# A change to a kernel

A Trainium2 kernel in raw Bass. Each change is traced through the code before it is run; then its result is given, and at the end why.

## The inputs

From the reference program:

~~~python
kernel_name = 'mk_gnn_preln_d2_gnn_r8_34df1c'
~~~

The reference program's inputs, by name, type and shape:

~~~text
x: float32 [12500, 128]
src: int32 [200000]
dst: int32 [200000]
edge_attr_128: float32 [200000, 128]
edge_weight1: float32 [200000, 1]
L0_gnn_eps: float32 [1]
L0_gnn_W1: float32 [128, 128]
L0_gnn_b1: float32 [128]
L0_gnn_W2: float32 [128, 128]
L0_gnn_b2: float32 [128]
L1_gnn_gamma: float32 [128]
L1_gnn_beta: float32 [128]
L1_gnn_Wt: float32 [256, 128]
L1_gnn_bt: float32 [128]
L1_gnn_Wq: float32 [128, 128]
L1_gnn_bq: float32 [128]
L1_gnn_Wk: float32 [128, 128]
L1_gnn_bk: float32 [128]
L1_gnn_Wv: float32 [128, 128]
L1_gnn_bv: float32 [128]
~~~

## The kernel

This version passes the check below. Parts that the changes do not touch are left out, as marked.

~~~python
from contextlib import ExitStack
import numpy as np
import concourse.bass as bass
from concourse import mybir
from concourse.alu_op_type import AluOpType as ALU
F32 = mybir.dt.float32
I32 = mybir.dt.int32
BF16 = mybir.dt.bfloat16
ACT = mybir.ActivationFunctionType
AX = mybir.AxisListType
P = 128
D = 128
N = 12500
E = 200000
WIN = 40
SUB = 2
BLOCK = P * SUB
BPC = 8
CHUNK = BPC * BLOCK
COLS = BPC * SUB
NCH = -(-E // CHUNK)
NBLK = NCH * BPC
QUADS = COLS // 4
CW = BPC * WIN
# ... lines 25 to 27 left out
TILES = -(-(N + WIN) // P)
NP = TILES * P
PARTS = 4
WIDE = 96
QSPAN = SPAN - WIN + WIDE
# ... lines 33 to 37 left out
PB = 112
KB = NBLK // PB
# ... lines 40 to 46 left out
MT = 2
MW = MT * P
STEPS = 7
assert (NCH - MID_PEEL) % 4 == 2 and 2 ** STEPS >= NCH and NCH * P == NP and NP >= MW
assert TILES % (2 * GT) == 0 and NBLK % PB == 0 and NCH % 4 == 2 and HALF <= 512
def wait(eng, sem, value):
    if isinstance(value, int) and value <= 0:
        return
    eng.wait_ge(sem, value)
# ... lines 56 to 62 left out
def engine_loop(eng, start, end):
    return eng.bass.Fori(start, end, engines=[eng.engine], hint_back_edge=True, head_slot={eng.engine: 0})
class Chunk:
    def __init__(self, base, n):
        self.j, self.k = n % 2, n % 4
        self.c = n if base is None else 4 * base + n
        self.h = n // 2 if base is None else 2 * base + n // 2
        self.g = n // 4 if base is None else base + n // 4
        self.last = base is None and n == NCH - 1
        self.at = n if base is None else None
        self.base, self.n = base, n
        self.two_before = (n - 2) % 4, (n - 2) // 4 + 1 if base is None else base + (n - 2) // 4 + 1
# ... lines 75 to 84 left out
def over_stages(eng, step, deep=4, peel=PEEL, ahead=0):
    def at(base, n):
        step(*(Chunk(base, n - k) if base is not None or 0 <= n - k < NCH else None for k in range(-ahead, deep)))
# ... lines 88 to 96 left out
def build_gnn(nc, a):
    with ExitStack() as ctx:
        def sb(name, shape, dt=F32):
            return ctx.enter_context(nc.sbuf_tensor(name, shape, dt))
# ... lines 101 to 103 left out
        qk = nc.dram_tensor("qk_cols", [D, NW], F32, kind="Internal").ap()
        ck = nc.dram_tensor("qk_bias_cols", [1, NW], F32, kind="Internal").ap()
        fades = nc.dram_tensor("fades", [2, SPAN], F32, kind="Internal").ap()
        first = nc.dram_tensor("first_starts", [1, NBLK + NCH], F32, kind="Internal").ap()
        g = {
            "acc": sb("acc", [P, NW]),
            "ident": sb("ident", [P, P]),
            "ones": sb("ones", [P, P]),
            "iota": sb("iota", [P, WIN]),
# ... lines 113 to 120 stand in the diff
            "pos": sb("pos", [1, NCH], I32),
            "idx0": sb("idx0", [P, COLS], I32),
            "rows_init": sb("rows_init", [33, 1]),
            "ln_eps": sb("ln_eps", [P, 1]),
# ... lines 125 to 130 stand in the diff
        with nc.sbuf_tensor("rows", [33, NW], F32) as rows:
            g["rows"] = rows
            attention_sweeps(nc, a, g, arow, qk, ck, fades, first, res, span)
class Stage:
    def __init__(self, nc, ctx, name):
        self.nc, self.ctx, self.name, self.sems = nc, ctx, name, []
    def sb(self, name, shape, dt=F32):
        return self.ctx.enter_context(self.nc.sbuf_tensor(f"{self.name}_{name}", shape, dt))
    def two(self, name, shape, dt=F32):
# ... lines 140 to 153 left out
        at = 0
# ... lines 155 to 161 left out
def head(nc, a, g, first, qk, ck, raw0, raw1, idx, weights):
    with ExitStack() as ctx:
        st = Stage(nc, ctx, "head")
        iota_i = st.sb("iota_i", [P, WIN], I32)
        tiles_i = st.sb("tiles_i", [1, NCH], I32)
# ... lines 167 to 171 left out
        by_block = st.sb("by_block", [PB, KB, BLOCK], I32)
        by_edge = st.sb("by_edge", [P, NBLK, SUB], I32)
        low, high = st.sb("low_p", [PB, KB]), st.sb("high_p", [PB, KB])
        low_row, high_row, wide = (st.sb(x, [1, NBLK]) for x in ("low_row", "high_row", "wide"))
        chunk_low, latest = st.sb("chunk_low", [1, NCH]), st.sb("latest", [1, NCH])
        steps_i, steps = st.sb("steps_i", [1, NCH], I32), st.sb("steps", [1, NCH])
# ... lines 178 to 192 left out
        def _(sp):
# ... lines 194 to 196 left out
            sp.dma_start(by_edge[:, :, :], a["dst_cols"].rearrange("p (b s) -> p b s", s=SUB)).then_inc(dst_in, 16)
# ... lines 198 to 210 left out
        def _(gp):
            gp.memset(g["ident"][:, :], 0.0).then_inc(zeroed, 1)
            gp.iota(iota_i[:, :], pattern=[[1, WIN]], base=0, channel_multiplier=0).then_inc(iota_ready, 1)
            gp.iota(tiles_i[:, :], pattern=[[P, NCH]], base=0, channel_multiplier=0).then_inc(iota_ready, 1)
            gp.iota(steps_i[:, :], pattern=[[MW, NCH]], base=0, channel_multiplier=0).then_inc(steps_ready, 1)
            gp.wait_ge(zeroed, 1)
            gp.affine_select(out=g["ident"][:, :], in_=g["ident"][:, :], compare_op=ALU.not_equal, fill=1.0,
                             base=0, pattern=[[-1, P]], channel_multiplier=1).then_inc(identity_ready, 1)
# ... lines 219 to 224 left out
        def _(act):
            act.wait_ge(ones_ready, 1)
            act.activation(g["acc"][:, :], g["ones"][:, 0:1].to_broadcast([P, NW]), ACT.Copy, scale=0.0).then_inc(acc_ready, 1)
            act.wait_ge(acc_ready, 1)
        @block.vector
        def _(v):
            v.memset(zero[:, :], 0.0).then_inc(zero_ready, 1)
            v.memset(g["ones"][:, :], 1.0).then_inc(ones_ready, 1)
# ... lines 233 to 240 left out
            v.tensor_scalar(g["eps1"][:, :], g["eps1"][:, :], 1.0, None, ALU.add).then_inc(float_ready, 1)
# ... lines 242 to 255 left out
            v.tensor_scalar(latest[:, :], chunk_low[:, :], float(SPAN - WIN), None, ALU.add).then_inc(latest_ready, 1)
            v.tensor_copy(start[0:1, NBLK:NBLK + NCH], chunk_low[:, :]).then_inc(start_ready, 1)
            v.wait_ge(latest_ready, 1)
            v.tensor_tensor(by_chunk(start[0:1, 0:NBLK]), by_chunk(low_row[:, :]),
                            latest[:, :].unsqueeze(2).to_broadcast([1, NCH, BPC]), ALU.min).then_inc(start_ready, 1)
            v.wait_ge(start_ready, 2)
            v.tensor_tensor(wide[:, :], high_row[:, :], start[0:1, 0:NBLK], ALU.subtract).then_inc(tables_ready, 1)
# ... lines 263 to 265 left out
            v.tensor_scalar(ahead[0:1, 0:NCH - 1], lows[0:1, 1:NCH], float(-MW), 0.0, ALU.add, ALU.max).then_inc(judged, 1)
# ... lines 267 to 281 left out
            v.tensor_tensor(g["spots"][0][:, :], lag[STEPS % 2][:, at:], steps[:, :], ALU.add).then_inc(lagged, 1)
            v.tensor_reduce(three[0:1, 0:1], falls[0:1, 0:NCH - 1], AX.X, ALU.max).then_inc(judged, 1)
            v.wait_ge(tables_ready, 3)
            v.tensor_scalar(three[0:1, 1:2], widest[:, :], float(1 - WIN), None, ALU.add).then_inc(judged, 1)
            v.wait_ge(lagged, STEPS + 2)
            v.tensor_scalar(three[0:1, 2:3], g["spots"][0][0:1, NCH - 1:NCH], -1.0, float(NP - MW),
                            ALU.mult, ALU.add).then_inc(judged, 1)
# ... lines 289 to 291 left out
            v.tensor_scalar(again[:, :], reach[:, :], 0.0, float(WIN), ALU.is_gt, ALU.mult).then_inc(judged, 1)
            v.wait_ge(judged, 12)
            v.tensor_tensor(g["span"][0:1, 0:1], widest[:, :], again[:, :], ALU.add).then_inc(judged, 1)
# ... lines 295 to 299 left out
        def _(pe):
            pe.wait_ge(identity_ready, 1)
            def turn(column, out, ready, turned):
                pe.wait_ge(ready, 1)
                for k in range(KB):
                    at = 512 * (k // 4) + PB * (k % 4)
                    mm = pe.matmul(out[0:1, at:at + PB], column[:, k:k + 1], g["ident"][0:PB, 0:PB], start=True, stop=True)
                mm.then_inc(turned, 1)
            turn(low, low_ps, low_ready, low_turned)
            turn(high, high_ps, high_ready, high_turned)
def next_windows(v, g, w, capped, bank):
    half = NBLK // 2
# ... lines 312 to 314 left out
    v.tensor_copy(g["base"][:, :], capped[:, :]).then_inc(w["tables"], 1)
    v.tensor_tensor(g["offset"][:, :].rearrange("p (c b) -> p c b", b=BPC),
                    capped[:, 0:NBLK].rearrange("p (c b) -> p c b", b=BPC),
                    capped[:, NBLK:NBLK + NCH].unsqueeze(2).to_broadcast([1, NCH, BPC]),
                    ALU.subtract).then_inc(w["tables"], 1)
    v.tensor_scalar(g["start"][:, :], g["start"][:, :], float(WIN), None, ALU.add).then_inc(w["tables"], 1)
    v.wait_ge(w["spread"], 2)
    for k in range(2):
        v.tensor_tensor(g["rel"][:, k * half:(k + 1) * half, :], g["dst"][:, k * half:(k + 1) * half, :],
                        bank[k][:, 0:half].unsqueeze(2).to_broadcast([P, half, SUB]),
# ... lines 325 to 328 left out
def spread_starts(pe, g, w, capped, bank):
    half = NBLK // 2
    pe.wait_ge(w["capped"], 1)
    for k in range(2):
        pe.matmul(bank[k][:, 0:half], g["ones"][0:1, :], capped[:, k * half:(k + 1) * half],
                  start=True, stop=True).then_inc(w["spread"], 1)
    pe.wait_ge(w["tables"], 7)
def spot(eng, reg, g, c):
    eng.load([reg], g["pos"][0:1, bass.ds(c, 1)])
    return eng.snap(reg, min_val=0, max_val=NP - MW)
def onehot_op(v, g, out, c, op=ALU.is_equal):
    rel = g["rel"][:, bass.ds(c * BPC, BPC), :].rearrange("p b s -> p (b s)")
    return v.tensor_tensor(out[:, :, :], g["iota"][:, :].unsqueeze(1).to_broadcast([P, COLS, WIN]),
                           rel.unsqueeze(2).to_broadcast([P, COLS, WIN]), op)
def load_bases(eng, regs, g, c):
    eng.load(regs, g["base"][0:1, bass.ds(c * BPC, BPC)])
def load_span(eng, reg, g, c):
    eng.load([reg], g["base"][0:1, bass.ds(NBLK + c, 1)])
def load_offsets(eng, regs, g, c):
    eng.load(regs, g["offset"][0:1, bass.ds(c * BPC, BPC)])
def window(eng, reg):
    return eng.snap(reg, min_val=0, max_val=N)
def inside(eng, reg):
    return eng.snap(reg, min_val=0, max_val=SPAN - WIN)
def moment_buffers(st, g, name, tiles=MT):
# ... lines 354 to 364 left out
def deviation(act, m, s, c, g, tiles=MT):
# ... lines 366 to 374 left out
def hold(gp, g, held, c):
    wait(gp, held, c)
    gp.tensor_tensor(g["spare"][0:1, 0:1], g["ones"][0:1, 0:1], g["ones"][0:1, 0:1], ALU.mult).then_inc(held, 1)
def gather_chunk(gp, idx, rows, out, done, op=ALU.bypass, cols=range(COLS)):
    for k in cols:
        gp.indirect_dma_start(out=out[:, k, :], out_offset=None, in_=rows[:, :], compute_op=op,
                              in_offset=bass.IndirectOffsetOnAxis(ap=idx[:, k:k + 1], axis=0)).then_inc(done, 16)
def gin_sweeps(nc, a, g, h0, first, res, arow, qk, ck):
    with ExitStack() as ctx:
        st = Stage(nc, ctx, "gin")
        W = {k: st.sb("w_" + k, [P, D]) for k in ("W1", "W2", "Wt", "Wq", "WkT", "b2", "bt")}
        col = {k: st.sb("c_" + k, [P, 1]) for k in ("b1", "bq", "bk", "gamma", "beta")}
        raw0, raw1 = st.sb("raw0", [P, COLS, D]), st.sb("raw1", [P, AHEAD, D])
        idx = [st.sb(f"idx{k}", [P, COLS], I32) for k in range(4)]
# ... lines 389 to 393 left out
        span = nc.values_load(g["span"][0:1, 0:1], min_val=0, max_val=N + WIN)
        hs = [st.sb(f"hs{k}", [P, COLS, D]) for k in range(4)]
        xg, hg = ([st.sb(f"{x}{u}", [P, GT, D]) for u in range(4)] for x in ("xg", "hg"))
        h0n, zT = st.sb("n_h0", [P, MT, D]), st.sb("n_zT", [P, MW])
        mg = [moment_buffers(st, g, f"mg{u}", GT) for u in range(2)]
        mr, m0 = moment_buffers(st, g, "mr", COLS), moment_buffers(st, g, "m0")
        hot = st.two("hot", [P, COLS, WIN])
        x, r, A = st.two("x", [P, MT, D]), st.two("r", [P, MT, D]), st.two("A", [P, MT, D])
        u, hT, q = st.sb("n_u", [P, MW]), st.sb("n_hT", [P, MW]), st.sb("n_q", [P, MW])
        y, x1, h2, hn = (st.sb("n_" + k, [P, MT, D]) for k in ("y", "x1", "h2", "hn"))
# ... lines 404 to 408 left out
        t_ps, a_ps = ta_bank[:, 0:MW], ta_bank[:, MW:2 * MW]
        q_ps, k_ps, c_ps = qk_bank[:, 0:MW], qk_bank[:, MW:2 * MW], c_bank[0:1, 0:MW]
        z_ps = c_bank[:, MW:2 * MW]
        bank = [qk_bank, c_bank]
        capped = hs[3][0:1, :, :].rearrange("p k d -> p (k d)")[:, 0:NBLK + NCH]
        w = {"capped": st.sem("w_capped"), "tables": st.sem("w_tables"), "spread": st.sem("w_spread")}
        held, lists_again = st.sem("held"), st.sem("lists_again")
        idx_in, gathered = ([st.sem(f"{k}_{n}") for n in range(4)] for k in ("idx_in", "gathered"))
        x_in, r_out, a_out, q_out = st.sem2("x_in"), st.sem2("r_out"), st.sem2("a_out"), st.sem2("q_out")
        hot_ready, sums_ready, added = st.sem("hot_ready"), st.sem("sums_ready"), st.sem("added")
# ... lines 419 to 422 left out
        names = ("h0n", "z_ps", "zT", "u_ps", "u_sb", "y_ps", "y_sb", "x1", "h2", "r", "hn", "t_ps", "hT", "a_ps", "a_sb",
# ... lines 424 to 445 left out
        rows_at = lambda rows, at: rows[bass.ds(at, MW), :].rearrange("(t p) d -> p t d", p=P)
        with nc.Fori(0, span + 1, WIN):
            with nc.Block() as block:
                @block.sync
                def _(sp):
# ... lines 451 to 453 left out
                    def first_lists():
                        for m in range(NCH - 4, NCH):
                            sp.wait_ge(gathered[m % 4], landed(Chunk(None, m)))
                        for n in range(1, 5):
                            sp.dma_start(idx[n % 4][:, :], src[n]).then_inc(lists_again, 16)
                    def step(a1, f, p0, p1, p2, r4, a5):
                        if a1 and (a1.at is None or a1.at > 4):
                            wait(sp, gathered[a1.k], landed(Chunk(a1.base, a1.n - 4)))
                            sp.dma_start(idx[a1.k][:, :], src[bass.ds(a1.c, 1)].rearrange("a p k -> p (a k)")).then_inc(idx_in[a1.k], 16)
# ... lines 463 to 469 left out
                        if f and f.at is not None and f.at < len(groups):
                            for G in groups[f.at]:
                                node_rows(G)
                        if a5:
# ... lines 474 to 480 left out
                            sp.dma_start(qk[:, bass.ds(at, MW)], kq[m.j][:, :]).then_inc(q_out[m.j], 16)
                            wait(sp, s["c_sb"], m.c + 1)
                            sp.dma_start(ck[:, bass.ds(at, MW)], cq[m.j][:, :]).then_inc(q_out[m.j], 16)
# ... lines 484 to 498 left out
                def _(gp):
                    def step(f, bk, p1, p2, r4, a5):
                        if f and f.at != 0:
# ... lines 502 to 509 left out
                            gather_chunk(gp, idx[f.k], a["x"] if f.at is not None and f.at < RAW else h0, hs[f.k], gathered[f.k],
# ... lines 511 to 513 left out
                def _(pe):
                    spread_starts(pe, g, w, capped, bank)
                    def add_rows(bk):
                        c, j = bk.c, bk.j
                        wait(pe, gathered[bk.k], landed(bk))
                        if bk.at is not None and bk.at < RAW:
                            pe.wait_ge(rows_normed, COLS * (bk.at + 1))
                        wait(pe, hot_ready, c + 1)
                        wait(pe, added, (c - 1) * BPC)
                        for b in range(BPC):
                            for k in range(b * SUB, (b + 1) * SUB):
                                mm = pe.matmul(sums[j][:, b * WIN:(b + 1) * WIN], hs[bk.k][:, k, :], hot[j][:, k, :],
                                               start=(k % SUB == 0), stop=(k % SUB == SUB - 1))
                        mm.then_inc(sums_ready, 1)
                    def first_product(m):
                        at = spot(pe, u_reg, g, m.c)
                        wait(pe, added, (m.c + 1) * BPC)
                        wait(pe, s["u_sb"], m.c)
                        pe.matmul(u_ps, W["W1"][:, :], g["acc"][:, bass.ds(at, MW)], start=True, stop=False)
                        wait(pe, s["zT"], m.c + 1)
                        pe.matmul(u_ps, W["W1"][:, :], zT[:, :], start=False, stop=True).then_inc(s["u_ps"], 1)
                    def turn_own(m):
                        wait(pe, s["h0n"], (m.c + 1) * MT)
                        wait(pe, s["zT"], m.c)
                        for t in range(MT):
                            mm = pe.transpose(z_ps[:, t * P:(t + 1) * P], h0n[:, t, :], g["ident"][:, :])
                        mm.then_inc(s["z_ps"], 1)
                    def second_product(m):
                        wait(pe, s["u_sb"], m.c + 1)
                        wait(pe, s["y_sb"], m.c)
                        for t in range(MT):
                            mm = pe.matmul(y_ps[:, t * P:(t + 1) * P], u[:, t * P:(t + 1) * P], W["W2"][:, :],
                                           start=True, stop=True)
                        mm.then_inc(s["y_ps"], 1)
                    def turn(m):
                        wait(pe, s["hn"], (m.c + 1) * MT)
                        wait(pe, s["hT"], m.c)
                        for t in range(MT):
                            mm = pe.transpose(t_ps[:, t * P:(t + 1) * P], hn[:, t, :], g["ident"][:, :])
                        mm.then_inc(s["t_ps"], 1)
                    def by_source(m):
                        wait(pe, s["hT"], m.c + 1)
                        wait(pe, s["a_sb"], m.c)
                        for t in range(MT):
                            mm = pe.matmul(a_ps[:, t * P:(t + 1) * P], hT[:, t * P:(t + 1) * P], W["Wt"][:, :],
                                           start=True, stop=True)
                        mm.then_inc(s["a_ps"], 1)
# ... lines 561 to 581 left out
                def _(act):
# ... lines 583 to 602 left out
                    def norm0(m):
                        wait(act, s0["shift"], m.c + 1)
                        wait(act, s["z_ps"], m.c)
                        for t in range(MT):
# ... lines 607 to 616 left out
                    def affine(m):
                        wait(act, s["t_ps"], m.c + 1)
                        wait(act, s["q_ps"], m.c)
                        act.activation(hT[:, :], t_ps, ACT.Identity, bias=col["beta"][:, 0:1],
# ... lines 621 to 630 left out
                    def norm1(m):
                        wait(act, s1["shift"], m.c + 1)
                        wait(act, s["r"], m.c)
                        for t in range(MT):
                            act.activation(h2[:, t, :], x1[:, t, :], ACT.Relu, bias=m1["shift"][:, t:t + 1],
                                           scale=m1["rstd"][:, t:t + 1]).then_inc(s["h2"], 1)
                    def norm2(m):
                        wait(act, s2["shift"], m.c + 1)
                        wait(act, s["t_ps"], m.c)
                        for t in range(MT):
                            act.activation(hn[:, t, :], h2[:, t, :], ACT.Identity, bias=m2["shift"][:, t:t + 1],
                                           scale=m2["rstd"][:, t:t + 1]).then_inc(s["hn"], 1)
                    def step(f, bk, p1, p2, r4, a5):
# ... lines 644 to 663 left out
                        if bk and bk.at is not None and bk.at < RAW:
                            edge_rows(bk.at)
                        if f and f.at is not None and f.at < len(groups):
# ... lines 667 to 674 left out
                def _(v):
# ... lines 676 to 683 left out
                    def edge_rows(n):
                        wait(v, gathered[n % 4], landed(Chunk(None, n)))
# ... lines 686 to 688 left out
                    def own(m):
                        wait(v, x_in[m.j], 16 * (m.h + 1))
                        moments(v, [x[m.j][:, k, :] for k in range(MT)], m0, s0, m.c, w["tables"])
                    def residual(m):
                        wait(v, s["y_ps"], m.c + 1)
                        v.tensor_tensor(y[:, :, :], y_ps.rearrange("p (t d) -> p t d", t=MT),
                                        W["b2"][:, :].unsqueeze(1).to_broadcast([P, MT, D]), ALU.add).then_inc(s["y_sb"], 1)
                        wait(v, s["r"], m.c)
                        wait(v, s["y_sb"], m.c + 1)
                        v.scalar_tensor_tensor(out=x1[:, :, :], in0=y[:, :, :], scalar=0.0, in1=x[m.j][:, :, :],
                                               op0=ALU.max, op1=ALU.add).then_inc(s["x1"], 1)
                        wait(v, s["x1"], m.c + 1)
                        moments(v, [x1[:, k, :] for k in range(MT)], m1, s1, m.c, w["tables"])
                    def sources(m):
                        wait(v, a_out[m.j], 16 * m.h)
                        wait(v, s["a_ps"], m.c + 1)
                        v.tensor_tensor(A[m.j][:, :, :], a_ps.rearrange("p (t d) -> p t d", t=MT),
                                        W["bt"][:, :].unsqueeze(1).to_broadcast([P, MT, D]), ALU.add).then_inc(s["a_sb"], 1)
                    def renorm(m):
                        wait(v, s["h2"], (m.c + 1) * MT)
                        moments(v, [h2[:, k, :] for k in range(MT)], m2, s2, m.c, w["tables"])
                        wait(v, r_out[m.j], 16 * m.h)
                        v.tensor_tensor(r[m.j][:, :, :], x1[:, :, :], h2[:, :, :], ALU.add).then_inc(s["r"], 1)
                    def add_sums(bk):
                        load_bases(v, dve_regs, g, bk.c)
                        for b in range(BPC):
                            at = window(v, dve_regs[b])
# ... lines 716 to 719 left out
                            wait(v, added, bk.c * BPC + b)
                            v.tensor_tensor(g["acc"][:, bass.ds(at, WIN)], g["acc"][:, bass.ds(at, WIN)],
                                            sums[bk.j][:, b * WIN:(b + 1) * WIN], ALU.add).then_inc(added, 1)
                    def step(f, bk, p1, p2, r4, a5):
# ... lines 724 to 730 left out
                        if p1:
                            wait(v, s["h2"], p1.c * MT)
# ... lines 733 to 737 left out
                        if bk:
                            wait(v, s["h0n"], bk.c * MT)
                            scales(v, m0, s0, bk.c)
                        if p1:
                            wait(v, s["hn"], p1.c * MT)
                            scales(v, m2, s2, p1.c)
                        if bk and bk.at is not None and bk.at < RAW:
                            edge_rows(bk.at)
                        if f and f.at is not None and f.at < len(groups):
# ... lines 747 to 755 left out
                    v.wait_ge(added, NCH * BPC)
            st.renew()
        return span
def attention_sweeps(nc, a, g, arow, qk, ck, fades, first, res, span):
    with ExitStack() as ctx:
        st = Stage(nc, ctx, "attention")
        acc, rows = g["acc"], g["rows"]
        wgt = st.two("wgt", [P, COLS])
        idx = st.two("idx", [P, COLS], I32)
        t = [st.sb(f"t{k}", [P, COLS, D]) for k in range(4)]
# ... lines 766 to 771 stand in the diff
        qw, cw = st.two("qw", [P, QSPAN]), st.two("cw", [P, SPAN])
        zeros = st.sb("zeros", [1, QSPAN], BF16)
        miss, attn = st.sb("miss", [P, COLS, WIN]), st.sb("attn", [P, COLS])
        biased = st.sb("biased", [P, COLS, WIN])
        masked = st.two("masked", [P, COLS, WIN])
        xm = st.sb("xm", [P, CW])
        bm = st.sb("bm", [2 * WIN, BPC // 2])
        mdiff, fade = st.sb("mdiff", [1, SPAN]), st.two("fade", [P, SPAN])
        e_hot = st.two("e_hot", [P, COLS, WIDE])
        pre_ps, t_ps = st.ps("pre_ps"), st.ps("t_ps")
        sc_ps = st.ps("sc_q", (P, 1024))
        xm_bank, row_bank = st.ps("xm_bank"), st.ps("row_bank")
        sum_ps, tot_ps = st.ps("sum_ps"), st.ps("tot_ps")
        bank = [xm_bank, row_bank]
        end_ps = xm_bank[:, 0:MT * (D + 1)].rearrange("p (t n) -> p t n", t=MT)
        w = {"capped": st.sem("w_capped"), "tables": st.sem("w_tables"), "spread": st.sem("w_spread")}
        held = st.sem("held")
        rr_in, o_out = st.sem2("rr_in"), st.sem2("o_out")
        idx_in, qw_in, fade_in, fade_out = (st.sem2(x) for x in ("idx_in", "qw_in", "fade_in", "fade_out"))
        gathered = [[st.sem(f"gathered_{k}_{q}") for q in range(QUADS)] for k in range(4)]
        ev_in, edge_in = st.sem2("ev_in"), g["edge_in"]
        wgt_in = st.sem2("wgt_in")
# ... lines 794 to 800 stand in the diff
            (nc.sync, "att_sp"), (nc.vector, "att_last"), (nc.vector, "att_mid")))
        rr_reg, o_reg, end_reg = (e.alloc_register(x) for e, x in (
            (nc.sync, "att_rr"), (nc.sync, "att_out"), (nc.scalar, "att_end")))
        block_regs = [nc.vector.alloc_register(f"att_block{b}") for b in range(BPC)]
        pe_regs = [[nc.tensor.alloc_register(f"att_pe{k}_{b}") for b in range(BPC)] for k in range(4)]
        half = COLS // 2
        rows_at = lambda rows, at: rows[bass.ds(at, MW), :].rearrange("(t p) d -> p t d", p=P)
        start_in, cleared, rows_ready = g["start_in"], g["cleared"], g["rows_ready"]
        capped = t[3][0:1, :, :].rearrange("p k d -> p (k d)")[:, 0:NBLK + NCH]
        nc.sync.wait_ge(g["start_out"], 16)
        nc.sync.dma_start(g["start"][:, :], first).then_inc(start_in, 16)
        nc.scalar.activation(rows[:, :], g["ones"][0:33, 0:1].to_broadcast([33, NW]), ACT.Copy,
# ... lines 813 to 819 left out
        for j in range(2):
            nc.vector.memset(e_hot[j][:, :, :], 0.0).then_inc(cleared, 1)
# ... lines 822 to 826 left out
        nc.vector.wait_ge(start_in, 16)
        with nc.Fori(0, span + 1, WIN):
            with nc.Block() as block:
                @block.sync
                def _(sp):
                    def loads(f):
                        c, h, j = f.c, f.h, f.j
                        if f.at == 0:
                            sp.wait_ge(w["tables"], 7)
# ... lines 836 to 843 stand in the diff
                            sp.dma_start(evT[half][:, :],
                                         a["edge_attr_cols"][bass.ds(c, 1), :, half * CHUNK // 2:(half + 1) * CHUNK // 2].rearrange(
# ... lines 846 to 856 stand in the diff
                        wait(sp, fade_out[j], 16 * (h + 1))
                        sp.dma_start(fade[j][:, :], fades[j:j + 1, :].to_broadcast([P, SPAN])).then_inc(fade_in[j], 16)
                    def own_rows(e):
                        at = spot(sp, rr_reg, g, e.c)
                        wait_alone(sp, w["tables"], o_out[e.j], 16 * e.h)
                        sp.dma_start(rr[e.j][:, :, :], rows_at(res, at)).then_inc(rr_in[e.j], 16)
                    def store(e):
                        at = spot(sp, o_reg, g, e.c)
                        wait_alone(sp, w["tables"], o_out[1 - e.j], 16 * (e.h + e.j))
                        wait(sp, s["end_sum"], e.c + 1)
                        sp.dma_start(rows_at(a["out"], at), rr[e.j][:, :, :]).then_inc(o_out[e.j], 16)
                    def step(f, mid, late, last, c4, c5, c6):
# ... lines 869 to 880 left out
                def _(gp):
                    def step(f, bk):
                        if f:
# ... lines 884 to 886 left out
                            wait(gp, s["t_used"], PARTS * (f.c - 3))
                            hold(gp, g, held, f.c)
                            for q in range(QUADS):
                                gather_chunk(gp, g["idx0"] if f.at == 0 else idx[f.j], arow, t[f.k], gathered[f.k][q],
                                             cols=range(4 * q, 4 * q + 4))
                    over_chunks(gp, step)
                @block.tensor
                def _(pe):
                    spread_starts(pe, g, w, capped, bank)
# ... lines 896 to 902 stand in the diff
                        if q % 2 == 0:
                            wait(pe, ev_in[q // 2], 16 * (c + 1))
                        pe.matmul(pre_ps[:, :], w_edge[:, :], evT[q // 2][:, 512 * (q % 2):512 * (q % 2 + 1)],
# ... lines 906 to 912 stand in the diff
                        mm.then_inc(s["t_ps"], 1)
                    def scores(f, q):
                        c, h, j = f.c, f.h, f.j
                        if q == 0:
                            wait(pe, qw_in[j], 32 * (h + 1))
                            wait(pe, s["biased"], BPC * c)
                        for n in range(4 * q, 4 * q + 4):
                            if n % SUB == 0:
                                off = inside(pe, pe_regs[f.k][n // SUB])
                            o = 512 * (n // half) + (n % half) * WIN
                            mm = pe.matmul(sc_ps[:, o:o + WIDE], tT[q % 2][:, (n % 4) * P:(n % 4 + 1) * P],
                                           qw[j][:, bass.ds(off, WIDE)], start=True, stop=True)
                        mm.then_inc(s["sc_q"], 1)
# ... lines 926 to 933 stand in the diff
                        mm.then_inc(s["xm_ps"], 1)
# ... lines 935 to 973 stand in the diff
                        mm.then_inc(s["end_ps"], 1)
                    def step(f, mid, late, last, e):
                        if f:
                            load_offsets(pe, pe_regs[f.k], g, f.c)
                            turn_rows(f, 0)
                        if mid:
                            turn_scores(mid)
                        if f:
# ... lines 982 to 984 left out
                        if mid:
                            spread_maxima(mid)
# ... lines 987 to 995 left out
                            turn_gelu(f, 3)
                            scores(f, 3)
                        if mid:
                            spread_running(mid)
                        if late:
                            sums(late)
                    over_stages(pe, step, 5, 2 * PEEL)
                @block.scalar
# ... lines 1004 to 1011 stand in the diff
                        act.activation(t[f.k][:, 4 * q:4 * q + 4, :].rearrange("p k d -> p (k d)"), t_ps[:, :],
                                       ACT.Copy).then_inc(s["t_sb"], 1)
                    def exps(bk):
                        c, h, j = bk.c, bk.h, bk.j
                        wait(act, s["mdiff"], c + 1)
                        wait(act, fade_out[1 - j], 16 * (h + j))
                        act.activation(fade_row[:, :], mdiff[:, :], ACT.Exp).then_inc(s["fade"], 1)
                        wait(act, s["below"], BPC * (c + 1))
                        wait(act, s["sums_ps"], c - 1)
                        act.activation(e_hot[j][:, :, 0:WIN], masked[j][:, :, :], ACT.Exp).then_inc(s["e_hot"], 1)
                        wait(act, s["fade"], c + 1)
                        wait(act, fade_in[j], 16 * h)
                        wait(act, s["sadded"], c - 1)
                        act.dma_start(fades[j:j + 1, :], fade_row[:, :]).then_inc(fade_out[j], 16)
# ... lines 1026 to 1034 stand in the diff
                        for k in range(MT):
                            act.activation(end_ps[:, k, 0:D], end_ps[:, k, 0:D], ACT.Gelu,
                                           scale=rden[:, k:k + 1]).then_inc(s["end_gelu"], 1)
                    def step(f, mid, late, last, e):
                        if f:
                            gelu(f, 0)
                            gelu(f, 1)
                            copy_t(f, 0)
                            gelu(f, 2)
                            copy_t(f, 1)
                            gelu(f, 3)
                        if e:
                            end_gelu(e)
# ... lines 1048 to 1050 left out
                        if mid:
                            exps(mid)
# ... lines 1053 to 1056 left out
                def _(v):
                    next_windows(v, g, w, capped, bank)
                    by_b = lambda x: x.rearrange("p (b s) n -> p b s n", s=SUB)
                    win3 = lambda x: x.rearrange("p (b n) -> p b n", n=WIN)
# ... lines 1061 to 1063 left out
                    def score(f):
                        c, h, j = f.c, f.h, f.j
                        load_offsets(v, block_regs, g, c)
                        for b in range(BPC):
                            off = inside(v, block_regs[b])
# ... lines 1069 to 1071 left out
                            if b % (BPC // 2) == 0:
                                wait(v, s["sc_q"], QUADS * c + (QUADS // 2 if b == 0 else QUADS))
                            cols, o = slice(b * SUB, (b + 1) * SUB), 512 * (b * SUB // half) + b * SUB % half * WIN
                            v.tensor_tensor(biased[:, cols, :], sc_ps[:, o:o + SUB * WIN].rearrange("p (s n) -> p s n", s=SUB),
                                            cw[j][:, bass.ds(off, WIN)].unsqueeze(1).to_broadcast([P, SUB, WIN]),
                                            ALU.add).then_inc(s["biased"], 1)
                        wait(v, s["miss"], c + 1)
                        wait(v, s["biased"], BPC * (c + 1))
                        v.scalar_tensor_tensor(biased[:, :, :], miss[:, :, :], 0.0, biased[:, :, :],
                                               ALU.is_equal, ALU.mult).then_inc(s["prod"], 1)
                        wait(v, s["prod"], c + 1)
                        v.tensor_reduce(attn[:, :], biased[:, :, :], AX.X, ALU.add).then_inc(s["score"], 1)
                        wait(v, s["score"], c + 1)
                        wait(v, wgt_in[j], 16 * (h + 1))
                        v.tensor_tensor(attn[:, :], attn[:, :], wgt[j][:, :],
                                        ALU.mult).then_inc(s["attn"], 1)
                        wait(v, s["attn"], c + 1)
                        wait(v, s["e_hot"], c - 1)
                        v.scalar_tensor_tensor(masked[j][:, :, :], miss[:, :, :], -FAR,
# ... lines 1091 to 1097 stand in the diff
                        c, h, j = last.c, last.h, last.j
                        load_span(v, last_reg, g, c)
                        at = window(v, last_reg)
# ... lines 1101 to 1109 stand in the diff
                        v.tensor_tensor(nodes, nodes, sum_ps[:, 0:SPAN], ALU.add).then_inc(s["added"], 1)
                        wait(v, s["sfaded"], c + 1)
                        v.tensor_tensor(total, total, tot_ps[32:33, 0:SPAN], ALU.add).then_inc(s["sadded"], 1)
# ... lines 1113 to 1119 stand in the diff
                        c = bk.c
                        load_span(v, mid_reg, g, c)
# ... lines 1122 to 1131 stand in the diff
                            wait(v, s["raised"], BPC * c + b)
                            v.tensor_tensor(some, some, row_bank[0:1, b * WIN:(b + 1) * WIN], ALU.max).then_inc(s["raised"], 1)
                        wait(v, s["raised"], BPC * (c + 1))
                        wait(v, s["fade"], c)
# ... lines 1136 to 1155 stand in the diff
                        v.reciprocal(rden[:, :], den[:, :]).then_inc(s["rden"], 1)
                    def end_sum(e):
                        wait(v, s["end_gelu"], MT * (e.c + 1))
                        wait(v, rr_in[e.j], 16 * (e.h + 1))
                        v.tensor_tensor(rr[e.j][:, :, :], end_ps[:, :, 0:D], rr[e.j][:, :, :], ALU.add).then_inc(s["end_sum"], 1)
                    def step(f, mid, late, last, e):
                        if last:
                            add_sums(last)
                        if f:
# ... lines 1165 to 1179 stand in the diff
                    v.wait_ge(s["kept"], NCH)
            st.renew()
def kernel(x, src, dst, edge_attr_128, edge_weight1, L0_gnn_eps, L0_gnn_W1, L0_gnn_b1, L0_gnn_W2, L0_gnn_b2,
           L1_gnn_gamma, L1_gnn_beta, L1_gnn_Wt, L1_gnn_bt, L1_gnn_Wq, L1_gnn_bq, L1_gnn_Wk, L1_gnn_bk,
           L1_gnn_Wv, L1_gnn_bv):
    import concourse.bacc as bacc
    from concourse.bass_utils import run_bass_kernel_spmd
    pad = NCH * CHUNK - E
    def chunked(v, fill):
        v = np.concatenate([np.asarray(v).reshape(-1), np.full(pad, fill, np.asarray(v).dtype)])
        return v.reshape(NCH, BPC, P, SUB).transpose(0, 2, 1, 3)
    dst_pad = np.concatenate([np.asarray(dst), np.full(pad, N, np.asarray(dst).dtype)])
    cols = lambda v: np.ascontiguousarray(v.transpose(1, 0, 2, 3).reshape(P, NBLK * SUB))
    edges = np.pad(np.asarray(edge_attr_128), ((0, pad), (0, 0))).reshape(NCH, BPC, P, SUB, D)
    arrays = {
# ... lines 1195 to 1197 left out
        "dst_blocks": dst_pad.reshape(NBLK, BLOCK),
# ... lines 1199 to 1214 left out
~~~

## The check

Each version is built for the chip and then run in the instruction-level simulator with its race detector on. The run must end, and the outputs must be finite and agree with the reference within bounds. A version can fail by a data race, a semaphore race, a deadlock, NaN or inf, wrong values, a read of memory that it has not written, or a refusal by the build. The simulator fills memory that was never written with NaN and refuses most reads of bytes that still belong to an earlier tile. The race detector takes semaphore waits and drains, with what follows from them, as order. Queue order serves between TensorE's matmuls and transposes, except in the row-tile case below; on another engine it does not order a compute instruction's write after an earlier compute instruction's read, whatever the distance. It also counts as data races, when nothing orders them, two engines on one PSUM bank and 32-partition quadrant, reads included; two matmuls from different row tiles of one tiling mode into one bank and quadrant; and two Pool instructions in which different Q7 cores both read or both write the same 16 partitions, the cores being counted from each operand's start partition. A wait on an engine's compute instruction covers its earlier compute instructions. Most reads of SBUF or PSUM bytes last written under another tensor's name are refused, padding included.

## Change 1, to the kernel above

~~~diff
--- before.py
+++ after.py
@@ -113,8 +113,6 @@
             "dst": sb("dst", [P, NBLK, SUB]),
             "rel": sb("rel", [P, NBLK, SUB]),
             "start": sb("start", [1, NBLK + NCH]),
-            "base": sb("base", [1, NBLK + NCH], I32),
-            "offset": sb("offset", [1, NBLK], I32),
             "span": sb("span", [1, 1], I32),
             "spots": [sb("spots_first", [1, NCH]), sb("spots_later", [1, NCH])],
             "spot": sb("spot", [1, NCH]),
@@ -125,6 +123,8 @@
             "eps1": sb("eps1", [P, 1]),
             "spare": sb("spare", [1, 1]),
         }
+        places = sb("places", [33, NBLK + NCH], I32)
+        g["base"], g["offset"] = places[0:1, :], places[32:33, 0:NBLK]
         for k in ("weights_in", "spot_ready", "raw0_in", "raw1_in", "start_out", "start_in", "cleared", "rows_ready", "edge_in"):
             g[k] = ctx.enter_context(nc.semaphore(k))
         span = gin_sweeps(nc, a, g, h0, first, res, arow, qk, ck)
@@ -766,6 +766,7 @@
         evT = [st.sb(f"evT{half}", [P, CHUNK // 2]) for half in range(2)]
         w_edge, wv, bv = st.sb("w_edge", [P, D]), st.sb("wv", [P, D + 1]), st.sb("bv", [33, D + 1])
         rr, den, rden = st.two("rr", [P, MT, D]), st.sb("den", [P, MT]), st.sb("rden", [P, MT])
+        pairs = st.sb("pairs", [P, BPC, WIN])
         tc, lines = st.sb("tc", [P, MW]), st.sb("lines", [65, SPAN])
         mnew, own_total, fade_row = lines[0:1, :], lines[32:33, 0:MW], lines[64:65, :]
         tT = st.two("tT", [P, 512])
@@ -794,7 +795,7 @@
         names = ("pre_ps", "tT_sb", "t_ps", "t_sb", "sc_q", "miss", "biased", "prod", "score", "attn", "masked", "xm", "xm_ps",
                  "bm", "bm_ps", "mold", "raised", "mnew_ps", "mdiff", "kept", "fade", "below", "e_hot",
                  "t_used", "sums_ps", "faded", "added", "sfaded", "sadded",
-                 "took", "end_ps", "den", "rden", "end_gelu", "end_sum")
+                 "pairs", "took", "end_ps", "den", "rden", "end_gelu", "end_sum")
         s = {k: st.sem("a_" + k) for k in names}
         src = a["src_chunks"]
         sp_reg, last_reg, mid_reg = (e.alloc_register(x) for e, x in (
@@ -836,8 +837,7 @@
                         load_span(sp, sp_reg, g, c)
                         k, uses = f.two_before
                         if f.at != 0:
-                            for q in range(QUADS):
-                                wait(sp, gathered[k][q], 64 * uses)
+                            wait(sp, gathered[k][QUADS - 1], 64 * uses)
                             sp.dma_start(idx[j][:, :], src[bass.ds(c, 1)].rearrange("a p k -> p (a k)")).then_inc(idx_in[j], 16)
                         for half in range(2):
                             wait(sp, s["pre_ps"], QUADS * (c - 1) + 2 * half + 2)
@@ -846,11 +846,8 @@
                                              "a d e -> d (a e)")).then_inc(ev_in[half], 16)
                         wait(sp, s["attn"], c - 1)
                         sp.dma_start(wgt[j][:, :], a["wgt_cols"][:, bass.ds(c * COLS, COLS)]).then_inc(wgt_in[j], 16)
-                        wait(sp, s["sc_q"], QUADS * (c - 1))
                         at = window(sp, sp_reg)
                         sp.dma_start(qw[j][:, :], qk[:, bass.ds(at, QSPAN)]).then_inc(qw_in[j], 16)
-                        wait(sp, s["biased"], BPC * (c - 1))
-                        at = window(sp, sp_reg)
                         sp.dma_start(cw[j][:, :], ck[:, bass.ds(at, SPAN)].to_broadcast([P, SPAN])).then_inc(qw_in[j], 16)
                     def spread_fade(bk):
                         c, h, j = bk.c, bk.h, bk.j
@@ -896,7 +893,8 @@
                     def turn_rows(f, q):
                         c, h, j = f.c, f.h, f.j
                         wait(pe, gathered[f.k][q], 64 * (f.g + 1))
-                        wait(pe, s["tT_sb"], QUADS * c + q)
+                        if q > 0:
+                            wait(pe, s["tT_sb"], QUADS * c + q)
                         for k in range(4):
                             pe.matmul(pre_ps[:, k * P:(k + 1) * P], t[f.k][:, 4 * q + k, :], g["ident"][:, :], is_transpose=True,
                                       start=(k == 0), stop=False, skip_group_check=True)
@@ -906,7 +904,8 @@
                                   start=False, stop=True, skip_group_check=True).then_inc(s["pre_ps"], 1)
                     def turn_gelu(f, q):
                         c = f.c
-                        wait(pe, s["tT_sb"], QUADS * c + q + 1)
+                        if q == QUADS - 1:
+                            wait(pe, s["tT_sb"], QUADS * (c + 1))
                         wait(pe, s["t_sb"], QUADS * c + q)
                         for k in range(4):
                             mm = pe.transpose(t_ps[:, k * P:(k + 1) * P], tT[q % 2][:, k * P:(k + 1) * P], g["ident"][:, :])
@@ -926,8 +925,6 @@
                     def turn_scores(bk):
                         c = bk.c
                         wait(pe, s["xm"], c + 1)
-                        wait(pe, s["bm"], c)
-                        wait(pe, s["end_sum"], c - 3)
                         for k in range(BPC // 2):
                             mm = pe.transpose(xm_bank[0:2 * WIN, k * P:(k + 1) * P], xm[:, k * 2 * WIN:(k + 1) * 2 * WIN],
                                               g["ident"][:, :])
@@ -935,39 +932,34 @@
                     def spread_maxima(bk):
                         c = bk.c
                         wait(pe, s["bm"], c + 1)
-                        wait(pe, s["below"], BPC * c)
                         for k in range(BPC // 2):
-                            mm = pe.matmul(row_bank[0:1, k * 2 * WIN:(k + 1) * 2 * WIN], bm[:, k:k + 1],
-                                           g["ident"][0:2 * WIN, 0:2 * WIN], start=True, stop=True)
+                            mm = pe.transpose(row_bank[0:1, k * 2 * WIN:(k + 1) * 2 * WIN], bm[:, k:k + 1],
+                                              g["ident"][0:2 * WIN, 0:2 * WIN])
                         mm.then_inc(s["bm_ps"], 1)
                     def spread_running(bk):
                         wait(pe, s["raised"], BPC * (bk.c + 1))
                         pe.matmul(row_bank[:, 0:SPAN], g["ones"][0:1, :], mnew[:, :], start=True, stop=True).then_inc(s["mnew_ps"], 1)
                     def sums(bk):
                         c, h, j = bk.c, bk.h, bk.j
-                        wait(pe, s["t_sb"], QUADS * (c + 1))
                         wait(pe, s["e_hot"], c + 1)
-                        wait(pe, s["added"], c)
                         wait(pe, s["sadded"], c)
                         pe.matmul(sum_ps[:, 0:QSPAN], zeros[0:1, 0:P], zeros[:, :], start=True, stop=True, skip_group_check=True)
                         pe.matmul(tot_ps[0:33, 0:SPAN], zeros[0:1, 0:33], zeros[:, 0:SPAN], start=True, stop=True, skip_group_check=True)
-                        for b in range(BPC):
-                            off = inside(pe, pe_regs[bk.k][b])
+                        offs = [inside(pe, reg) for reg in pe_regs[bk.k]]
+                        for b, off in enumerate(offs):
                             for k in range(b * SUB, (b + 1) * SUB):
                                 mm = pe.matmul(sum_ps[:, bass.ds(off, WIDE)], t[bk.k][:, k, :], e_hot[j][:, k, :],
                                                start=False, stop=True, skip_group_check=True)
                             if (b + 1) % (BPC // PARTS) == 0:
                                 mm.then_inc(s["t_used"], 1)
-                        for b in range(BPC):
-                            off = inside(pe, pe_regs[bk.k][b])
-                            for k in range(b * SUB, (b + 1) * SUB):
-                                mm = pe.matmul(tot_ps[0:33, bass.ds(off, WIN)], g["ones"][:, 0:33], e_hot[j][:, k, 0:WIN],
-                                               start=False, stop=True, skip_group_check=True)
+                        wait(pe, s["pairs"], c + 1)
+                        for b, off in enumerate(offs):
+                            mm = pe.matmul(tot_ps[0:33, bass.ds(off, WIN)], g["ones"][:, 0:33], pairs[:, b, :],
+                                           start=False, stop=True, skip_group_check=True)
                         mm.then_inc(s["sums_ps"], 1)
                     def end_products(e):
                         c = e.c
                         wait(pe, s["took"], 2 * (c + 1))
-                        wait(pe, s["end_sum"], c)
                         for k in range(MT):
                             pe.matmul(end_ps[:, k, :], tc[:, k * P:(k + 1) * P], wv[:, :], start=True, stop=False)
                             mm = pe.matmul(end_ps[:, k, :], own_total[:, k * P:(k + 1) * P], bv[32:33, :], start=False, stop=True)
@@ -1004,8 +996,6 @@
                 def _(act):
                     def gelu(f, q):
                         wait(act, s["pre_ps"], QUADS * f.c + q + 1)
-                        wait(act, s["t_ps"], QUADS * f.c + q - 1)
-                        wait(act, s["sc_q"], QUADS * f.c + q - 1)
                         act.activation(tT[q % 2][:, :], pre_ps[:, :], ACT.Gelu).then_inc(s["tT_sb"], 1)
                     def copy_t(f, q):
                         wait(act, s["t_ps"], QUADS * f.c + q + 1)
@@ -1026,9 +1016,8 @@
                     def take(e):
                         at = spot(act, end_reg, g, e.c)
                         wait(act, s["end_ps"], e.c)
-                        wait(act, s["added"], e.c + 1)
+                        wait(act, s["sadded"], e.c + 1)
                         act.activation(tc[:, :], acc[:, bass.ds(at, MW)], ACT.Copy).then_inc(s["took"], 1)
-                        wait(act, s["sadded"], e.c + 1)
                         act.activation(own_total[:, :], rows[32:33, bass.ds(at, MW)], ACT.Copy).then_inc(s["took"], 1)
                     def end_gelu(e):
                         wait(act, s["rden"], e.c + 1)
@@ -1091,7 +1080,6 @@
                                                attn[:, :].unsqueeze(2).to_broadcast([P, COLS, WIN]),
                                                ALU.mult, ALU.add).then_inc(s["masked"], 1)
                         wait(v, s["masked"], c + 1)
-                        wait(v, s["xm_ps"], c)
                         x = by_b(masked[j][:, :, :])
                         v.tensor_tensor(win3(xm[:, :]), x[:, :, 0, :], x[:, :, 1, :], ALU.max).then_inc(s["xm"], 1)
                     def add_sums(last):
@@ -1101,9 +1089,7 @@
                         nodes, total = acc[:, bass.ds(at, SPAN)], rows[32:33, bass.ds(at, SPAN)]
                         wait(v, fade_in[j], 16 * (h + 1))
                         wait(v, s["took"], 2 * c)
-                        wait(v, s["added"], c)
                         v.tensor_tensor(nodes, nodes, fade[j][:, :], ALU.mult).then_inc(s["faded"], 1)
-                        wait(v, s["sadded"], c)
                         v.tensor_tensor(total, total, fade[j][32:33, :], ALU.mult).then_inc(s["sfaded"], 1)
                         wait(v, s["sums_ps"], c + 1)
                         wait(v, s["faded"], c + 1)
@@ -1113,7 +1099,6 @@
                     def block_maxima(bk):
                         c = bk.c
                         wait(v, s["xm_ps"], c + 1)
-                        wait(v, s["bm_ps"], c)
                         v.tensor_reduce(bm[:, :], xm_bank[0:2 * WIN, :].rearrange("p (k e) -> p k e", e=P), AX.X,
                                         ALU.max).then_inc(s["bm"], 1)
                     def raise_maxima(bk):
@@ -1122,10 +1107,10 @@
                         top = rows[0:1, bass.ds(window(v, mid_reg), SPAN)]
                         load_offsets(v, block_regs, g, c)
                         wait(v, s["kept"], c)
-                        wait(v, s["mnew_ps"], c)
                         v.tensor_tensor(mnew[:, :], top, top, ALU.max).then_inc(s["mold"], 1)
-                        for b in range(BPC):
-                            some = mnew[0:1, bass.ds(inside(v, block_regs[b]), WIN)]
+                        offs = [inside(v, reg) for reg in block_regs]
+                        for b, off in enumerate(offs):
+                            some = mnew[0:1, bass.ds(off, WIN)]
                             if b == 0:
                                 wait(v, s["mold"], c + 1)
                                 wait(v, s["bm_ps"], c + 1)
@@ -1136,20 +1121,24 @@
                         v.tensor_tensor(mdiff[:, :], top, mnew[:, :], ALU.subtract).then_inc(s["mdiff"], 1)
                         wait(v, s["mdiff"], c + 1)
                         v.tensor_tensor(top, top, mnew[:, :], ALU.max).then_inc(s["kept"], 1)
-                    def below_maxima(bk):
+                        return offs
+                    def below_maxima(bk, offs):
                         c, h, j = bk.c, bk.h, bk.j
-                        for b in range(BPC):
-                            off = inside(v, block_regs[b])
+                        for b, off in enumerate(offs):
                             if b == 0:
                                 wait(v, s["mnew_ps"], c + 1)
-                                wait(v, s["xm"], c + 1)
                             cols = slice(b * SUB, (b + 1) * SUB)
                             v.tensor_tensor(masked[j][:, cols, :], masked[j][:, cols, :],
                                             row_bank[:, bass.ds(off, WIN)].unsqueeze(1).to_broadcast([P, SUB, WIN]),
                                             ALU.subtract).then_inc(s["below"], 1)
+                    def pair_sums(bk):
+                        c, j = bk.c, bk.j
+                        wait(v, s["e_hot"], c + 1)
+                        wait(v, s["sums_ps"], c)
+                        e = by_b(e_hot[j][:, :, 0:WIN])
+                        v.tensor_tensor(pairs[:, :, :], e[:, :, 0, :], e[:, :, 1, :], ALU.add).then_inc(s["pairs"], 1)
                     def end_inverse(e):
                         c = e.c
-                        wait(v, s["end_gelu"], MT * c)
                         wait(v, s["end_ps"], c + 1)
                         v.tensor_scalar(den[:, :], end_ps[:, :, D], SM_EPS, None, ALU.add).then_inc(s["den"], 1)
                         wait(v, s["den"], c + 1)
@@ -1165,15 +1154,17 @@
                             misses(f)
                         if mid:
                             block_maxima(mid)
-                            raise_maxima(mid)
+                            offs = raise_maxima(mid)
                         if e:
                             end_inverse(e)
                         if mid:
-                            below_maxima(mid)
+                            below_maxima(mid, offs)
                         if e:
                             end_sum(e)
                         if f:
                             score(f)
+                        if mid:
+                            pair_sums(mid)
                     over_stages(v, step, 5, 2 * PEEL)
                     v.wait_ge(s["added"], NCH)
                     v.wait_ge(s["sadded"], NCH)
~~~

### Trace

**Step 1. The diff, hunk by hunk.**
- `base` [1, 882] and `offset` [1, 784] become rows 0 and 32 of `places` [33, 882] I32 (NCH = 98, NBLK = 784).
- New `pairs` [P, 8, 40] F32 and a semaphore `pairs`.
- SP `loads`: only `gathered[k][3]` is waited; the `sc_q` and `biased` waits and a second `window` go.
- PE `turn_rows`: `tT_sb` wait only for q > 0. `turn_gelu`: only for q = 3.
- `turn_scores`: drops `bm`, `end_sum`. `spread_maxima`: drops `below`, matmul becomes transpose.
- `sums`: drops `t_sb`, `added`; `tot_ps` is fed from `pairs`.
- `end_products`: drops `end_sum`.
- ACT: `gelu` drops `t_ps`, `sc_q`; `take` waits `sadded` once, up front.
- DVE: drops `xm_ps`, `added`, `sadded`, `bm_ps`, `mnew_ps`, `xm`, `end_gelu` waits; reuses `offs`; adds `pair_sums`.

**Step 2. `places`.** `next_windows` writes `base` and `offset` in full before any load, both now under the name `places`. The offset write starts at partition 32 from inputs at partition 0, a legal quadrant start. Space is 3528 B against 3528 + 3136 B, and `pairs` adds 1280 B. The total falls.

**Step 3. SP `idx` reload.** Does `gathered[k][3]` stand for quads 0 to 2? By the Trainium skill's DMA page, two DMAs through the same engine are not ordered; this trace does not rest on that wait alone. But `loads(c-1)` waited `pre_ps` up to 4(c-2)+4 = 4(c-1), so PE had passed all four `gathered` waits of chunk c-2. For c = 3, `loads(2)` waited 8, chunks 0 and 1. Closed by that `pre_ps` wait.

**Step 4. `qw`, `cw`.** `attn >= c-1` means `score(c-2)` passed `wait(v, s["sc_q"], ...)` at 4(c-1) and `wait(v, s["biased"], BPC * (c + 1))`. Both readers of the slot are done. Closed.

**Step 5. `pre_ps`, `tT`.** `turn_rows(c,0)` overwrites what `gelu(c-1,3)` read; `turn_gelu(c-1,3)` waited `tT_sb` 4c. For `turn_gelu(q)` with q = 1, 2 the `t_sb` wait names `copy_t(q-1)`, which ACT issues after `gelu(q)`. For q = 0, and for `gelu(2)` and `gelu(3)` against older `scores`, the PE order in lines 982 to 995 is left out. No finding.

**Step 6. `turn_scores`, `spread_maxima`.** `xm >= c+1` comes from `score(c)` in DVE step c, after `block_maxima(c-1)` and `end_sum(c-4)`. This covers `bm` c and `end_sum` c-3. `bm >= c+1` comes from DVE step c+1, after `below_maxima(c-1)` in step c. The [80, 1] transpose gives [1, 80] with an 80 by 80 identity, all F32. Closed.

**Step 7. `sums` and `pairs`.** `e_hot(c)` is issued by ACT in step c+1, after the `copy_t` of chunk c in step c. `sadded` follows `added` on DVE. `pair_sums(c)` waits `e_hot` c+1 and `sums_ps` c, so the last reader of `pairs` is done. `exps(c+2)` waits `sums_ps` c+1, and `sums(c)` waited `pairs` c+1, so the DVE read of `e_hot` is done too. A cycle? `pair_sums(c)` ends DVE step c+1 and needs `sums(c-1)`, which needs `pairs` c from step c, `e_hot` c and `sadded` c-1 from the start of step c+1. No cycle. The sum over k is linear, so values hold.

**Step 8. DVE waits.** `xm` write: `block_maxima(c-1)` waited `xm_ps` c. `bm` write: `raise_maxima(c-1)` waited `bm_ps` c. `mnew` write: `below_maxima(c-1)` waited `mnew_ps` c. `nodes` and `total`: `took` 2c means `take(c-1)` passed `sadded` c, a round trip through ACT that covers both adds. In-place `masked`: the `mnew_ps` wait follows from `xm`. `den`: `end_sum(c-1)` waited `end_gelu` MT*c. `offs`: `block_regs` is reloaded only in `score`, after `below_maxima`. All closed.

**Step 9. `end_products` without `end_sum`.** `end_ps` lies in `xm_bank`. `end_products(e)` writes it with `start=True`, while `end_sum(e-1)` on DVE reads `end_ps[:, :, 0:D]`. What orders the write after the read?
Steady state, step n = 50: e = 46, mid = 49. PE's `turn_scores(49)` waits `xm` 50, from `score(49)` in DVE step 49, after `end_sum(45)`. Covered.
Step 98: e = 94, mid = 97. `xm` 98 comes from DVE step 97, after `end_sum(93)`. Covered.

**Step 10. The tail, step 99.** Stages are f = n, mid = n-1, late = n-2, last = n-3, e = n-4. At n = 99 both f and mid are `None`, so `turn_scores` does not run. e = 95, and `end_sum(94)` sits in DVE step 98, after `block_maxima(97)`, `raise_maxima(97)`, `end_inverse(94)` and `below_maxima(97)`.
PE's latest DVE facts from step 98: `bm` 98, `raised` 784, `sadded` 96 (`add_sums(95)`, the start of DVE step 98), and `pairs` 97 (DVE step 97). None follows `end_sum(94)`.
`end_products(95)` waits `took` 192. `take(95)` waits `end_ps` 95 and `sadded` 96. ACT's `end_gelu(95)` needs `end_ps` 96, so `take(95)` must precede it, and the printed ACT step has room for it only in step 98. The waits of ACT step 98 are `rden` 95, `mdiff` 98, `below` 784 and `sums_ps` 96, again all before `end_sum(94)`.

**Step 11. Can a later wait on PE save it?** `sums(97)` in step 99 waits `pairs` 98, from `pair_sums(97)` after `end_sum(94)`. But `if late: sums(late)` is the last call of the PE step, and the `end_products` call lies in the unprinted lines before `turn_gelu(f, 3)`, the only room. It is therefore issued earlier. `end_gelu(94)` has finished, but `end_sum(94)` only starts from there and also needs `rr_in`. `end_sum` is otherwise waited only by SP's `store`, and for `end_sum(94)` that path does not return to PE before `end_products(95)`.
The same hole is at e = 96 (`end_sum(95)` in DVE step 99, `sadded` 97 at that step's start) and at e = 97.

**Step 12. Weighing.** The removals in steps 3 to 8 close where lines are printed. The `end_sum` wait was replaced by `turn_scores`' `xm` wait, which vanishes once the pipeline drains. There, PE writes the bank and quadrants that DVE may still be reading, with no semaphore path between them. A detector working from ordering reports it whatever the timing. The doubt lies in the omitted step lines. The forecast is a data race on `xm_bank` between `end_sum(94)` and `end_products(95)`.

Verdict before the run: it fails with a data race (chance of passing: 22 in 100).

### Result

The version failed with a data race.

~~~text
PsumBankConflict: PSUM bank conflict (core 0): PE WRITE(attention_xm_bank) and the earlier DVE READ(attention_xm_bank) both use PSUM bank 4, partitions 0-31, and nothing orders them: the earlier instruction is DVE instruction #7631 and engine PE is only synchronized with DVE instructions through #7630.
Prior Instruction I-14239 : DVE TensorTensor wait:S[attention_rr_in_0]>=768 out=[dt.float32@attention_rr0_set:[[256, 128], [1, 256]]] in=[dt.float32@attention_xm_bank_set:[[512, 128], [129, 2], [1, 128]], dt.float32@attention_rr0_set:[[256, 128], [1, 256]]] op=AluOpType.add  update:S[attention_a_end_sum]++1
Current Instruction I-10194 :  PE Matmult wait:S[attention_a_took]>=192 out=[dt.float32@attention_xm_bank_set:[[512, 128], [1, 129]]] in=[dt.float32@attention_wv_set:[[129, 128], [1, 129]], dt.float32@attention_tc_set:[[256, 128], [1, 128]]] start_tensor_calc=True stop_tensor_calc=False tile_size=(128, 128) tile_position=(0, 0) 
  Fi
~~~

## Trying a fix

Step 10 found this fault. The DVE read waits `rr_in_0` >= 768 = 16 * 48, so it is `end_sum(94)`; the PE write waits `took` >= 192, so it is `end_products(95)`. PE is ordered through #7630, one short of #7631. The message is cut at "Fi".

~~~diff
--- before.py
+++ after.py
@@ -961,4 +961,5 @@
                         c = e.c
                         wait(pe, s["took"], 2 * (c + 1))
+                        wait(pe, s["end_sum"], c)
                         for k in range(MT):
                             pe.matmul(end_ps[:, k, :], tc[:, k * P:(k + 1) * P], wv[:, :], start=True, stop=False)
~~~

Before `end_products(95)` PE now waits for `end_sum` 95, which covers `end_sum(94)`; e = 96 and 97 close alike. The awaited instruction belongs to the previous DVE step and needs nothing from the waiting PE step, so no cycle arises with `pair_sums`. No space or count changes. The other removed waits follow from remaining ones where lines are printed. The main doubt is a hidden fault in the `tT` order, which rests on left-out PE lines. Chance of passing: 90 in 100.

The patched version passed the check.

The run confirms that the restored wait closes the reported pair and that no other fault appears in the check; the patched version was not run on a chip. It cures the fault. It gives up one removed line of change 1, which is needed only in the last steps, and no permitted overlap. The forecast's doubt about `tT` rested on left-out PE lines. The other removals passed together, and no run tested any of them alone.

## Why change 1 failed

The rule that decides is the check's: two engines on one PSUM bank and quadrant need an order, reads included. The Trainium skill's PSUM page agrees: the hardware does not arbitrate, it raises `PSUM_COLLISION`, and colliding reads mostly get wrong data. A chip would be exposed whenever the two overlap, and a write landing first would destroy unread sums. Before the change, `wait(pe, s["end_sum"], c)` in `end_products` protected these lines.

The trace in hindsight. Steps 9 to 11 decided it, and their finding holds. Steps 8 and 10 each contain a false sentence that does not alter it.

Step 8: "`block_regs` is reloaded only in `score`". `raise_maxima` also calls `load_offsets(v, block_regs, g, c)`, before its snaps, which is harmless.

Step 10: "The waits of ACT step 98 are `rden` 95, `mdiff` 98, `below` 784 and `sums_ps` 96". `exps(97)` also waits `fade_out`, `fade` 98, `fade_in` and `sadded` 96.

The placing of `take(95)` and of the `end_products` call before `sums(97)` rested on left-out lines. The message confirms that no path reached PE before the write. Step 5 left the `tT` reuse open, and the patched version, which keeps those removals, settles it for the check.

To carry over. When a wait is dropped because another stage of a software pipeline implies it, check the steps in which the pipeline fills or drains, where that stage may not run while the access that needs the order still does.
